# Token-shift mix rebuilt from a scaled ScalarE copy plus a VectorE add, with the mix, embed and rows steps re-slotted and the first statistics split off

A Trainium2 kernel in raw Bass, reviewed for correctness before it was run.

## The reference

~~~python
import numpy as np
import jax
import jax.numpy as jnp
def _softmax(x, axis=-1):
    return jax.nn.softmax(x, axis=axis)
def _gelu(x):
    return jax.nn.gelu(x, approximate=True)
def _silu(x):
    return jax.nn.silu(x)
def _sigmoid(x):
    return jax.nn.sigmoid(x)
def _layernorm(x, axis=-1, eps=1e-05):
    m = jnp.mean(x, axis=axis, keepdims=True)
    v = jnp.var(x, axis=axis, keepdims=True)
    return (x - m) / jnp.sqrt(v + eps)
def _scatter_add(tgt, idx, src, axis=0):
    return tgt.at[idx].add(src)
def _segment_sum(src, seg, n):
    return jax.ops.segment_sum(src, seg, n)
kernel_name = 'mk_lm_tower_d1_tok_ids1024_r4_b146a3'
def setup_inputs(seed: int=0):
    np.random.seed(seed)
    _w = jnp.asarray
    def _rec_inputs():
        import jax
        import jax.numpy as jnp
        _rk = jax.random.key(seed)
        x = jax.random.randint(jax.random.fold_in(_rk, 1), (128, 128), 0, 30522, jnp.int32)
        mask_BS_i1_0 = jnp.where(jnp.ones((128, 128), dtype=bool), 1, 0).astype(jnp.int32)
        return (x, mask_BS_i1_0)
    x, mask_BS_i1_0 = _rec_inputs()
    def _L0_tok_setup():
        import jax, jax.numpy as jnp
        import numpy as np
        VOCAB = 30522
        HIDDEN = 256
        MAX_POS = 128
        TYPE_VOCAB = 2
        EPS = 1e-12
        key = jax.random.key(seed)
        k1, k2, k3, k4, k5 = jax.random.split(key, 5)
        B, S = (128, 128)
        input_ids = jax.random.randint(k1, (B, S), 0, VOCAB, dtype=jnp.int64)
        token_type_ids = jax.random.randint(k2, (B, S), 0, TYPE_VOCAB, dtype=jnp.int64)
        word_emb = jax.random.normal(k3, (VOCAB, HIDDEN), dtype=jnp.float32) * 0.02
        word_emb = word_emb.at[0].set(0.0)
        pos_emb = jax.random.normal(k4, (MAX_POS, HIDDEN), dtype=jnp.float32) * 0.02
        type_emb = jax.random.normal(k5, (TYPE_VOCAB, HIDDEN), dtype=jnp.float32) * 0.02
        gamma = jnp.ones((HIDDEN,), dtype=jnp.float32)
        beta = jnp.zeros((HIDDEN,), dtype=jnp.float32)
        return {'input_ids': input_ids, 'token_type_ids': token_type_ids, 'word_emb': word_emb, 'pos_emb': pos_emb, 'type_emb': type_emb, 'gamma': gamma, 'beta': beta}
    _L0_tok_all = _L0_tok_setup()
    _L0_tok_in = {k: v for k, v in _L0_tok_all.items() if k in ('word_emb', 'pos_emb', 'type_emb', 'gamma', 'beta')}
    del _L0_tok_all
    def _L0_attn_setup():
        import jax, jax.numpy as jnp
        import numpy as np
        N_HEADS = 16
        MAX_DIST = 64
        key = jax.random.key(seed)
        ks = jax.random.split(key, 7)
        B, S, D = (16, 128, 256)
        hd = D // N_HEADS
        num_rel = 2 * MAX_DIST + 1
        s = 0.02
        return {'x': jax.random.normal(ks[0], (B, S, D), dtype=jnp.float32), 'Wq': jax.random.normal(ks[1], (D, D), dtype=jnp.float32) * s, 'Wk': jax.random.normal(ks[2], (D, D), dtype=jnp.float32) * s, 'Wv': jax.random.normal(ks[3], (D, D), dtype=jnp.float32) * s, 'Eq': jax.random.normal(ks[4], (num_rel, hd), dtype=jnp.float32) * s, 'Ek': jax.random.normal(ks[5], (num_rel, hd), dtype=jnp.float32) * s, 'Ev': jax.random.normal(ks[6], (num_rel, hd), dtype=jnp.float32) * s}
    _L0_attn_all = _L0_attn_setup()
    _L0_attn_in = {k: v for k, v in _L0_attn_all.items() if k in ('Wq', 'Wk', 'Wv', 'Eq', 'Ek', 'Ev')}
    del _L0_attn_all
    def _L0_ffn_setup():
        import jax, jax.numpy as jnp
        import numpy as np
        DIM = 256
        def _reference_tuple_inner(x, W_r, W_k, W_v, mu_r, mu_k):
            B, T, C = x.shape
            x_prev = jnp.concatenate([jnp.zeros((B, 1, C), x.dtype), x[:, :-1, :]], axis=1)
            xr = mu_r * x + (1.0 - mu_r) * x_prev
            xk = mu_k * x + (1.0 - mu_k) * x_prev
            r = jax.nn.sigmoid(jnp.einsum('btc,dc->btd', xr, W_r))
            k = jnp.einsum('btc,dc->btd', xk, W_k)
            k_act = jnp.square(jax.nn.relu(k))
            out = r * jnp.einsum('btc,dc->btd', k_act, W_v)
            new_state = x[:, -1, :]
            return (out, new_state)
        key = jax.random.key(seed)
        ks = jax.random.split(key, 6)
        B, T, C = (8, 512, DIM)
        x = jax.random.normal(ks[0], (B, T, C), dtype=jnp.float32)
        s = 1.0 / np.sqrt(C)
        W_r = jax.random.uniform(ks[1], (C, C), jnp.float32, -s, s)
        W_k = jax.random.uniform(ks[2], (C, C), jnp.float32, -s, s)
        W_v = jax.random.uniform(ks[3], (C, C), jnp.float32, -s, s)
        mu_r = jax.random.uniform(ks[4], (C,), jnp.float32)
        mu_k = jax.random.uniform(ks[5], (C,), jnp.float32)
        return {'x': x, 'W_r': W_r, 'W_k': W_k, 'W_v': W_v, 'mu_r': mu_r, 'mu_k': mu_k}
    _L0_ffn_all = _L0_ffn_setup()
    _L0_ffn_in = {k: v for k, v in _L0_ffn_all.items() if k in ('W_r', 'W_k', 'W_v', 'mu_r', 'mu_k')}
    del _L0_ffn_all
    return {'x': x, 'mask_BS_i1_0': mask_BS_i1_0, 'L0_tok_word_emb': _L0_tok_in['word_emb'], 'L0_tok_pos_emb': _L0_tok_in['pos_emb'], 'L0_tok_type_emb': _L0_tok_in['type_emb'], 'L0_tok_gamma': _L0_tok_in['gamma'], 'L0_tok_beta': _L0_tok_in['beta'], 'L0_attn_Wq': _L0_attn_in['Wq'], 'L0_attn_Wk': _L0_attn_in['Wk'], 'L0_attn_Wv': _L0_attn_in['Wv'], 'L0_attn_Eq': _L0_attn_in['Eq'], 'L0_attn_Ek': _L0_attn_in['Ek'], 'L0_attn_Ev': _L0_attn_in['Ev'], 'L0_ffn_W_r': _L0_ffn_in['W_r'], 'L0_ffn_W_k': _L0_ffn_in['W_k'], 'L0_ffn_W_v': _L0_ffn_in['W_v'], 'L0_ffn_mu_r': _L0_ffn_in['mu_r'], 'L0_ffn_mu_k': _L0_ffn_in['mu_k']}
def reference(x, mask_BS_i1_0, L0_tok_word_emb, L0_tok_pos_emb, L0_tok_type_emb, L0_tok_gamma, L0_tok_beta, L0_attn_Wq, L0_attn_Wk, L0_attn_Wv, L0_attn_Eq, L0_attn_Ek, L0_attn_Ev, L0_ffn_W_r, L0_ffn_W_k, L0_ffn_W_v, L0_ffn_mu_r, L0_ffn_mu_k):
    import jax
    import jax.numpy as jnp
    def _L0_tok_ref(input_ids, token_type_ids, word_emb, pos_emb, type_emb, gamma, beta):
        import jax, jax.numpy as jnp
        import numpy as np
        VOCAB = 30522
        HIDDEN = 256
        MAX_POS = 128
        TYPE_VOCAB = 2
        EPS = 1e-12
        B, S = input_ids.shape
        pos = pos_emb[:S][None, :, :]
        x = word_emb[input_ids] + pos + type_emb[token_type_ids]
        mu = jnp.mean(x, axis=-1, keepdims=True)
        var = jnp.mean(jnp.square(x - mu), axis=-1, keepdims=True)
        y = (x - mu) * jax.lax.rsqrt(var + EPS) * gamma + beta
        return y
    def _L0_attn_ref(x, Wq, Wk, Wv, Eq, Ek, Ev):
        import jax, jax.numpy as jnp
        import numpy as np
        N_HEADS = 16
        MAX_DIST = 64
        B, S, D = x.shape
        H = N_HEADS
        hd = D // H
        r = jnp.arange(S)
        rel = jnp.clip(r[:, None] - r[None, :], -MAX_DIST, MAX_DIST) + MAX_DIST
        def proj(W):
            return jnp.einsum('bsd,de->bse', x, W).reshape(B, S, H, hd).transpose(0, 2, 1, 3)
        q, k, v = (proj(Wq), proj(Wk), proj(Wv))
        a_q = Eq[rel]
        a_k = Ek[rel]
        a_v = Ev[rel]
        content = jnp.einsum('bhld,bhmd->bhlm', q, k)
        rel_k = jnp.einsum('bhld,lmd->bhlm', q, a_k)
        rel_q = jnp.einsum('bhmd,lmd->bhlm', k, a_q)
        pos_pos = jnp.einsum('lmd,lmd->lm', a_q, a_k)
        scale = 1.0 / hd ** 0.5
        logits = (content + rel_k + rel_q + pos_pos) * scale
        attn = jax.nn.softmax(logits, axis=-1)
        out = jnp.einsum('bhlm,bhmd->bhld', attn, v) + jnp.einsum('bhlm,lmd->bhld', attn, a_v)
        return out.transpose(0, 2, 1, 3).reshape(B, S, D)
    def _L0_ffn_ref(x, W_r, W_k, W_v, mu_r, mu_k):
        import jax, jax.numpy as jnp
        import numpy as np
        DIM = 256
        def _reference_tuple_inner(x, W_r, W_k, W_v, mu_r, mu_k):
            B, T, C = x.shape
            x_prev = jnp.concatenate([jnp.zeros((B, 1, C), x.dtype), x[:, :-1, :]], axis=1)
            xr = mu_r * x + (1.0 - mu_r) * x_prev
            xk = mu_k * x + (1.0 - mu_k) * x_prev
            r = jax.nn.sigmoid(jnp.einsum('btc,dc->btd', xr, W_r))
            k = jnp.einsum('btc,dc->btd', xk, W_k)
            k_act = jnp.square(jax.nn.relu(k))
            out = r * jnp.einsum('btc,dc->btd', k_act, W_v)
            new_state = x[:, -1, :]
            return (out, new_state)
        return _reference_tuple_inner(x, W_r, W_k, W_v, mu_r, mu_k)[0]
    h = _L0_tok_ref(x, mask_BS_i1_0, L0_tok_word_emb, L0_tok_pos_emb, L0_tok_type_emb, L0_tok_gamma, L0_tok_beta)
    h = h + _L0_attn_ref(_layernorm(h, axis=-1), L0_attn_Wq, L0_attn_Wk, L0_attn_Wv, L0_attn_Eq, L0_attn_Ek, L0_attn_Ev)
    h = h + _L0_ffn_ref(_layernorm(h, axis=-1), L0_ffn_W_r, L0_ffn_W_k, L0_ffn_W_v, L0_ffn_mu_r, L0_ffn_mu_k)
    return h
_drawn_inputs = setup_inputs
def setup_inputs(seed=0):
    import zlib
    import numpy as np
    out = dict(_drawn_inputs(seed))
    spreads = {'L0_tok_gamma': (1.0, 0.2), 'L0_tok_beta': (0.0, 0.1)}
    factors = {'L0_attn_Wq': 8.0,
     'L0_attn_Wk': 8.0,
     'L0_attn_Eq': 8.0,
     'L0_attn_Ek': 8.0,
     'L0_attn_Ev': 8.0,
     'L0_ffn_mu_r': 6.897}
    for name, (base, spread) in spreads.items():
        noise = np.random.default_rng([zlib.crc32(name.encode()), seed]).standard_normal(out[name].shape)
        drawn = base * np.exp(spread * noise) if base else spread * noise
        out[name] = jnp.asarray(drawn.astype(out[name].dtype))
    for name, factor in factors.items():
        out[name] = (out[name] * factor).astype(out[name].dtype)
    return out
~~~

## The kernel before

This version passed the check below.

Parts that the change does not touch are left out, as marked.

~~~python
import concourse.bass as bass
from concourse import mybir
from contextlib import ExitStack
fp32 = mybir.dt.float32
bf16 = mybir.dt.bfloat16
i32 = mybir.dt.int32
ALU = mybir.AluOpType
ACT = mybir.ActivationFunctionType
P = 128
B, S, D = 128, 128, 256
H, HD = 16, 16
R = 64
GB = 4
NG = B // GB
TOK = GB * S
HB = H * GB
CT = D // P
NPART = 3
SLOTS = 6
TW = 2 * S - 1
VW = HD + 1
Q_PART = (0, 0, 0, 1, 1, 2)
K_PART = (0, 1, 2, 0, 1, 0)
KR = SLOTS * HD
KR1 = KR + NPART
RC = 8
NRC = S // RC
LAG = 4
RQ_ON_SCALAR = (3, 6, 9, 10, 11, 14)
SCALE = 1.0 / HD ** 0.5
LOWEST = -3.4028234e38
EPS_EMBED, EPS_NORM = 1e-12, 1e-5
def tower_kernel(nc, ids, types, word, pos, typ, gamma, beta, wq, wk, wv, eq, ek, ev,
                 wr_t, wk_t, wv_t, mu_r, mu_k, out):
    ctx = ExitStack()
    with ctx:
        def sb(name, shape, dt=fp32):
            return ctx.enter_context(nc.sbuf_tensor(name, shape, dt))
        def sem(name):
            return ctx.enter_context(nc.semaphore(name))
# ... lines 41 to 47 left out
        rows = sb("rows", [P, GB * D])
        mrows = sb("mrows", [P, GB * D])
        normT = sb("normT", [P, CT * GB * (S + 1)])
        parts = sb("parts", [P, NPART * CT * TOK], bf16)
        pv = sb("pv", [P, TOK])
        ot = sb("ot", [P, HB * VW])
        orel = sb("orel", [P, HD * HB])
        xrk = sb("xrk", [P, 2 * CT * TOK])
        xr, xk = xrk[:, 0:CT * TOK], xrk[:, CT * TOK:]
        kact = xr
        oav = xrk
        avt = sb("avt", [P, S * HD])
        ekw = sb("ekw", [P, TW], bf16)
        eqw = sb("eqw", [P, TW], bf16)
        w_q, w_k, w_v, w_r, w_fk, w_fv = (sb(n, [P, CT * D]) for n in
                                          ("w_q", "w_k", "w_v", "w_r", "w_fk", "w_fv"))
        ident = sb("ident", [P, P])
        pos0 = sb("pos0", [P, D])
        dtype_ = sb("dtype_", [P, D])
        gam = sb("gam", [P, D])
        bet = sb("bet", [P, D])
        mur = sb("mur", [P, CT])
        muk = sb("muk", [P, CT])
        neghalf = sb("neghalf", [P, GB])
        idt = sb("idt", [P, GB], i32)
        tyt = sb("tyt", [P, GB], i32)
        tyf = sb("tyf", [P, GB])
        bn = [sb(f"bn{i}", [P, GB * 6]) for i in range(3)]
        mv = [sb(f"mv{i}", [P, GB * 2]) for i in range(3)]
        rstd = [sb(f"rstd{i}", [P, GB]) for i in range(3)]
        mx = sb("mx", [P, HB])
        rden = sb("rden", [P, HB])
        ekf = rk[0:HD, 0:TW]
        ekr = rk[0:HD, TW:2 * TW]
        eqf = rk[0:HD, 2 * TW:3 * TW]
        prod = rk[0:HD, 3 * TW:4 * TW]
        rest = rk[0:HD, 4 * TW:5 * TW]
        ones = rk[0:HD, 5 * TW:5 * TW + 1]
        pp = rk[0:1, 6 * TW:7 * TW]
        k_tab = qs[0][0:HD, 0:NPART * TW]
        q_tab = qs[1][0:HD, 0:NPART * TW]
        pp_tab = ks[0][0:1, 0:NPART * TW]
        ps = [ctx.enter_context(nc.psum_tensor(f"ps{i}", [P, 512], fp32)) for i in range(8)]
        ev_wide = nc.dram_tensor("ev_wide", [TW, HD], fp32, kind="Internal")
        q_dram = nc.dram_tensor("q_dram", [NPART, D, TOK], bf16, kind="Internal").ap()
        k_dram = nc.dram_tensor("k_dram", [NPART, D, TOK], bf16, kind="Internal").ap()
        o_dram = nc.dram_tensor("o_dram", [S, HD, HB], fp32, kind="Internal").ap()
# ... lines 95 to 124 left out
        normed = [sem(f"normed{i}") for i in range(3)]
        scaled = sem("scaled")
        h_ready = sem("h_ready")
        part0 = sem("part0")
        part1 = sem("part1")
        part2 = sem("part2")
        q_out = [sem(f"q_out{e}") for e in range(CT)]
        k_out = [sem(f"k_out{e}") for e in range(CT)]
        q_in = sem("q_in")
        k_in = sem("k_in")
        centred = sem("centred")
        exp_done = sem("exp_done")
        oav_out = sem("oav_out")
        orel_in = sem("orel_in")
        rden_ready = sem("rden_ready")
        o_sum = sem("o_sum")
        h2_ready = sem("h2_ready")
        o_norm = sem("o_norm")
        diff_ready = sem("diff_ready")
        mixed = sem("mixed")
        squared = sem("squared")
        gated = sem("gated")
        result = sem("result")
        stored = sem("stored")
        passed = sem("passed")
        N_CONST = 16 * (6 + 5 + 2 + 2 + 1)
        N_SETUP_G = 5
        N_SETUP_V = 4 + 3 + 3 * 5 + 1 + 2 + 2
        EPS = (EPS_EMBED, EPS_NORM, EPS_NORM)
        USES = (12, 12, 17, 17, 9, 9)
        AV_BANK = (4, 5, 2, 3)
        EMBED_USES = ("t0", "t1", "q0", "q1", "k0", "k1", "v0", "v1")
        MIX_USES = ("t0", "t1", "r0", "r1", "k0", "k1", "v0", "v1")
        def n_rel(g, bank, c):
            return g * USES[bank] + c // 2
        def n_logit(g, u):
            return g * USES[2] + NRC // 2 + u // 2
        def n_probT(g, u):
            return g * USES[4] + u // 2
        def n_pv(g, q):
            return g * USES[0] + NRC // 2 + q
        def n_av(g, c):
            return (g + 1) * USES[AV_BANK[c]] - 1
        def n_embed(g, use):
            return g * len(EMBED_USES) + EMBED_USES.index(use)
        def n_mix(g, use):
            return g * len(MIX_USES) + MIX_USES.index(use)
        def rk_bank(c):
            return (0, 2)[c % 2]
        def rq_bank(c):
            return (1, 3)[c % 2]
        def past(g, n=1):
            return not isinstance(g, int) or g >= n
        def apart(eng):
            eng.sem_inc(passed, 1)
        MIX_AT = ((9, "combine"), (9, "residual"), (15, "stats2"), (16, "root2"), (16, "apply2"),
                  (16, "turn2", 0), (17, "turn2_out", 0), (17, "turn2", 1), (18, "turn2_out", 1),
                  (18, "diff"), (19, "mix_r"), (20, "mix_k"),
                  (20, "gate", 0), (21, "gate_out", 0), (22, "gate", 1), (23, "gate_out", 1),
                  (25, "key", 0), (26, "key_out", 0), (27, "square", 0), (28, "key", 1), (29, "key_out", 1),
                  (30, "square", 1),
                  (31, "value", 0), (32, "value_out", 0), (33, "value", 1), (34, "value_out", 1), (35, "store"))
        VALUES_AT = ((2, "v", 0), (4, "v_out", 0), (5, "v", 1), (7, "v_out", 1))
        EMBED_AT = ((4, "apply0"), (10, "gamma"), (16, "beta"), (17, "stats1"), (18, "root1"), (19, "apply1"),
                    (21, "turn1", 0), (22, "turn1_out", 0), (22, "turn1", 1), (23, "turn1_out", 1),
                    (23, "q", 0), (24, "q_out", 0), (25, "q_parts", 0), (24, "q", 1), (25, "q_out", 1), (26, "q_parts", 1),
                    (26, "k", 0), (27, "k_out", 0), (28, "k_parts", 0), (27, "k", 1), (28, "k_out", 1), (29, "k_parts", 1))
        ROWS_AT = ((28, "fetch"), (30, "gather", 0), (32, "gather", 1), (33, "gather", 2), (34, "gather", 3),
                   (36, "position"), (38, "type"), (40, "root0"))
        STEPS_AT = dict(mix=MIX_AT, values=VALUES_AT, embed=EMBED_AT, rows=ROWS_AT)
        AHEAD = {x[1]: d for what, d in (("mix", -1), ("values", 0), ("embed", 1), ("rows", 2)) for x in STEPS_AT[what]}
        PRODUCTS = ("turn2", "gate", "key", "value", "turn1", "q", "k", "v")
        def order(*kinds):
            attend = "attend" in kinds
            steps = []
            for slot in range(NRC + H + LAG + 5):
                here = [tuple(x) for kind, steps_at in STEPS_AT.items() for at, *x in steps_at
                        if kind in kinds and at == slot]
                u = slot - NRC
                v, c = u - LAG, u - LAG - H
                if attend and u >= 0:
                    if u % 2 and 3 <= u < H + 3:
                        steps.append(("exp", (u - 3) // 2))
                    if 0 < u <= H:
                        steps.append(("centre", u - 1))
                    if 0 < v <= H:
                        steps.append(("prob_out", v - 1))
# ... lines 212 to 233 left out
        def run(steps, table, g):
            for name, *arg in steps:
                if name in table:
                    d = AHEAD.get(name, 0)
                    table[name](g[0] + d, (g[1] + d) % 2, *arg)
        def pipeline(eng, table):
            everything = order("rows", "embed", "values", "attend", "mix")
            run(order("rows"), table, (-2, 0))
# ... lines 242 to 252 left out
        def _(sp):
            def load(dst, src):
                sp.dma_start(dst, src).then_inc(const_in, 16)
            for dst, src in ((w_q, wq), (w_k, wk), (w_v, wv), (w_r, wr_t), (w_fk, wk_t), (w_fv, wv_t)):
                load(dst[:, :].rearrange("p (c n) -> p c n", c=CT), src.rearrange("(c p) n -> p c n", p=P))
# ... lines 258 to 271 left out
            load(avt[:, :], bass.AP(ev_wide, 0, [[HD, P], [1, S * HD]]))
            sp.wait_ge(setup_v, N_SETUP_V)
            for s in range(SLOTS):
                sp.dma_start(ekw[s * HD:(s + 1) * HD, :], k_tab[:, K_PART[s] * TW:(K_PART[s] + 1) * TW]).then_inc(slots_in, 16)
# ... lines 276 to 278 left out
            sp.wait_ge(slots_in, 16 * (2 * SLOTS + NPART))
            def fetch(g, par):
                if past(g):
                    sp.wait_ge(words_in, 16 * GB * g)
# ... lines 283 to 287 left out
            def parts_to_dram(g, e, dram, n_parts, out_done, in_done):
# ... lines 289 to 292 left out
                sp.dma_start(dram.rearrange("k (c p) t -> c p k t", p=P)[e],
                             parts3[:, :, e * TOK:(e + 1) * TOK]).then_inc(out_done[e], 16)
            def parts_to_slots(g, dram, slots, part_of, out_done, in_done):
                for e in range(CT):
                    sp.wait_ge(out_done[e], 16 * (g + 1))
                for s in range(SLOTS):
                    sp.dma_start(slots[s * HD:(s + 1) * HD, :].rearrange("p (n t) -> p n t", t=TOK),
                                 dram[part_of[s]].rearrange("(n d) t -> d n t", d=HD)).then_inc(in_done, 16)
            def q_parts(g, par, e):
                parts_to_dram(g, e, q_dram, 4 * g + e + 1, q_out, q_in)
                if e == 1:
                    parts_to_slots(g, q_dram, qs[par], Q_PART, q_out, q_in)
            def k_parts(g, par, e):
                parts_to_dram(g, e, k_dram, 4 * g + 2 + e + 1, k_out, k_in)
                if e == 1:
                    parts_to_slots(g, k_dram, ks[par], K_PART, k_out, k_in)
            def weigh_rel_out(g, par, c):
                if c == 0 and past(g):
                    sp.wait_ge(orel_in, 16 * g)
# ... lines 312 to 334 left out
        def _(pool):
# ... lines 336 to 344 left out
            pool.wait_ge(const_in, N_CONST)
            pool.wait_ge(setup_v, N_SETUP_V)
            def inverse_root(kind, g):
                pool.wait_ge(meanvar[kind], GB * (g + 1))
                apart(pool)
                gps.tensor_scalar(rstd[kind][:, :], mv[kind][:, 1::2], EPS[kind], None, ALU.add).then_inc(eps_added[kind], 1)
                pool.wait_ge(eps_added[kind], g + 1)
                gps.tensor_tensor(rstd[kind][:, :], rstd[kind][:, :], neghalf[:, :], ALU.pow).then_inc(rstd_ready[kind], 1)
            rows3 = rows[:, :].rearrange("p (b n) -> p b n", b=GB)
            def gather(g, par, b):
                if b == 0:
                    pool.wait_ge(ids_in, 32 * (g + 1))
# ... lines 357 to 359 left out
                gps.indirect_dma_start(rows[:, b * D:(b + 1) * D], None, word,
                                       bass.IndirectOffsetOnAxis(ap=idt[:, b:b + 1], axis=0)).then_inc(words_in, 16)
            def position(g, par):
                pool.wait_ge(words_in, 16 * GB * (g + 1))
                gps.tensor_tensor(rows3, rows3, pos0[:, :].unsqueeze(1).broadcast_to([P, GB, D]), ALU.add)\
                   .then_inc(pos_added, 1)
            def gamma_(g, par):
# ... lines 367 to 369 left out
                h3 = h[par][:, :].rearrange("p (b n) -> p b n", b=GB)
                gps.tensor_tensor(h3, rows3, gam[:, :].unsqueeze(1).broadcast_to([P, GB, D]), ALU.mult).then_inc(scaled, 1)
            def beta_(g, par):
                pool.wait_ge(scaled, g + 1)
                h3 = h[par][:, :].rearrange("p (b n) -> p b n", b=GB)
                gps.tensor_tensor(h3, h3, bet[:, :].unsqueeze(1).broadcast_to([P, GB, D]), ALU.add).then_inc(h_ready, 1)
            def centre(g, par, u):
                pool.wait_ge(empty[2 + u % 2], n_logit(g, u) + 1)
                part = rq3[:, GB * u:GB * (u + 1), :]
                gps.tensor_tensor(part, part, mx[:, GB * u:GB * (u + 1)].unsqueeze(2).broadcast_to([P, GB, S]),
                                  ALU.subtract).then_inc(centred, 1)
            def residual(g, par):
                pool.wait_ge(o_norm, g + 1)
                gps.tensor_tensor(h2[:, :], h2[:, :], h[par][:, :], ALU.add).then_inc(h2_ready, 1)
            def square(g, par, e):
                pool.wait_ge(empty_m, n_mix(g, f"k{e}") + 1)
                t = kact[:, e * TOK:(e + 1) * TOK]
                gps.tensor_tensor(t, t, t, ALU.mult).then_inc(squared, 1)
            pipeline(pool, dict(gather=gather, position=position, root0=lambda g, par: inverse_root(0, g),
                                gamma=gamma_, beta=beta_, root1=lambda g, par: inverse_root(1, g), centre=centre,
                                residual=residual, root2=lambda g, par: inverse_root(2, g), square=square))
        @block.scalar
        def _(act):
            act.wait_ge(setup_g, N_SETUP_G)
            def copy(dst, src):
                return nc.scalar.activation(dst, src, ACT.Copy)
            def turned(c):
                return nT[:, c * GB:(c + 1) * GB, 1:S + 1]
            def turn1_out(g, par, c):
                act.wait_ge(full_e, n_embed(g, f"t{c}") + 1)
                if past(g, 2):
                    act.wait_ge(mixed, 2 * CT * (g - 1))
                copy(turned(c), ps[6][:, :].rearrange("p (b s) -> p b s", b=GB)).then_inc(empty_e, 1)
            def first_part(g, e, use, out_done, n_out):
                act.wait_ge(full_e, n_embed(g, use) + 1)
                if not isinstance(n_out, int) or n_out > 0:
                    act.wait_ge(out_done[e], n_out)
                copy(parts3[:, 0, e * TOK:(e + 1) * TOK], ps[6][:, :]).then_inc(part0, 1)
            def second_part(g, e, use):
                act.wait_ge(empty_e, n_embed(g, use) + 1)
                copy(parts3[:, 1, e * TOK:(e + 1) * TOK], rows[:, e * TOK:(e + 1) * TOK]).then_inc(part1, 1)
            def q_out_(g, par, e):
                first_part(g, e, f"q{e}", k_out, 16 * g)
            def q_parts(g, par, e):
                second_part(g, e, f"q{e}")
            def k_out_(g, par, e):
# ... lines 416 to 418 left out
            def v_out(g, par, i):
                act.wait_ge(full_e, n_embed(g, f"v{i}") + 1)
                copy(vx4[:, 2 * i:2 * i + 2, :, 0:HD],
                     ps[6][:, :].rearrange("p (b h d) -> p b h d", b=2, d=HD)).then_inc(empty_e, 1)
            def relative(g, par, c):
                bank = rk_bank(c)
                act.wait_ge(full[bank], n_rel(g, bank, c) + 1)
                copy(rk3[:, :, RC * c:RC * (c + 1)],
                     ps[bank][:, :].rearrange("p (l n) -> p n l", n=HB)).then_inc(empty[bank], 1)
                if c in RQ_ON_SCALAR:
                    bank = rq_bank(c)
                    act.wait_ge(full[bank], n_rel(g, bank, c) + 1)
                    copy(rq3[:, :, RC * c:RC * (c + 1)],
                         ps[bank][:, :].rearrange("p (m n) -> p n m", n=HB)).then_inc(empty[bank], 1)
            def exp(g, par, n):
                act.wait_ge(centred, H * g + 2 * n + 2)
                part = rq3[:, GB * 2 * n:GB * (2 * n + 2), :]
                nc.scalar.activation(part, part, ACT.Exp, scale=SCALE).then_inc(exp_done, 1)
            def prob_out(g, par, u):
                bank = 4 + u % 2
                act.wait_ge(full[bank], n_probT(g, u) + 1)
                copy(rk[:, TOK * u:TOK * (u + 1)], ps[bank][:, :]).then_inc(empty[bank], 1)
            def weigh_out(g, par, q):
                act.wait_ge(full[0], n_pv(g, q) + 1)
                act.wait_ge(full[1], n_pv(g, q))
                copy(pv[:, :], ps[0][:, :]).then_inc(empty[0], 1)
            def weigh_rel_out(g, par, c):
                if c % 2 == 0:
                    bank = AV_BANK[c]
                    act.wait_ge(full[bank], n_av(g, c) + 1)
                    copy(oav[:, 512 * c:512 * (c + 1)], ps[bank][:, :]).then_inc(empty[bank], 1)
            def turn2_out(g, par, c):
                act.wait_ge(full_m, n_mix(g, f"t{c}") + 1)
                copy(turned(c), ps[7][:, :].rearrange("p (b s) -> p b s", b=GB)).then_inc(empty_m, 1)
            def gate_out(g, par, i):
                act.wait_ge(mixed, 2 * CT * (g + 1))
                act.wait_ge(full_m, n_mix(g, f"r{i}") + 1)
                nc.scalar.activation(mrows[:, TOK * i:TOK * (i + 1)], ps[7][:, :], ACT.Tanh,
                                     scale=0.5).then_inc(empty_m, 1)
            def key_out(g, par, e):
                act.wait_ge(full_m, n_mix(g, f"k{e}") + 1)
                nc.scalar.activation(kact[:, e * TOK:(e + 1) * TOK], ps[7][:, :], ACT.Relu).then_inc(empty_m, 1)
            pipeline(act, dict(turn1_out=turn1_out, q_out=q_out_, q_parts=q_parts, k_out=k_out_, k_parts=k_parts,
                               v_out=v_out, relative=relative, exp=exp, prob_out=prob_out, weigh_out=weigh_out,
                               weigh_rel_out=weigh_rel_out, turn2_out=turn2_out, gate_out=gate_out, key_out=key_out))
        @block.vector
        def _(dve):
            vec = nc.vector
            done = [0]
            def link(ins):
                done[0] += 1
                ins.then_inc(setup_v, 1)
                dve.wait_ge(setup_v, done[0])
            def split_table(tab, x, left, rows):
                for n in range(NPART):
                    part = tab[:, n * TW:(n + 1) * TW]
                    link(vec.tensor_copy(part, x))
                    if n < NPART - 1:
                        link(vec.tensor_tensor(left, x, part, ALU.subtract))
                    x = left
            dve.wait_ge(const_in, N_CONST)
            for t in (ekf, eqf):
                link(vec.tensor_copy(t[:, 0:R - 1], t[:, R - 1:R].broadcast_to([HD, R - 1])))
                link(vec.tensor_copy(t[:, 3 * R:TW], t[:, 3 * R - 1:3 * R].broadcast_to([HD, R - 1])))
            link(vec.tensor_copy(ekr, ekf[:, ::-1]))
            link(vec.memset(ones, 1.0))
            link(vec.tensor_tensor(prod, ekf, eqf, ALU.mult))
            split_table(k_tab, ekr, rest, HD)
            split_table(q_tab, eqf, rest, HD)
            dve.wait_ge(pp_sum, 1)
            link(vec.tensor_copy(pp, ps[7][0:1, 0:TW]))
            split_table(pp_tab, pp, rest[0:1, :], 1)
            link(vec.tensor_tensor(pos0[:, :], pos0[:, :], rows[:, 0:D], ALU.add))
            link(vec.tensor_tensor(dtype_[:, :], rows[:, D:2 * D], rows[:, 0:D], ALU.subtract))
            for i in range(2):
                link(vec.memset(ks[i][KR:KR1, :], 1.0))
            assert done[0] == N_SETUP_V
            dve.wait_ge(setup_g, N_SETUP_G)
            def statistics(kind, g, src):
                for b in range(GB):
                    vec.bn_stats(bn[kind][:, 6 * b:6 * b + 6], src[:, b * D:(b + 1) * D]).then_inc(stats[kind], 1)
                for b in range(GB):
                    dve.wait_ge(stats[kind], GB * g + b + 1)
                    apart(dve)
                    vec.bn_aggr(mv[kind][:, 2 * b:2 * b + 2], bn[kind][:, 6 * b:6 * b + 6]).then_inc(meanvar[kind], 1)
            def normalise(kind, g, src, dst):
                dve.wait_ge(rstd_ready[kind], g + 1)
                for b in range(GB):
                    vec.tensor_scalar(dst[:, b * D:(b + 1) * D], src[:, b * D:(b + 1) * D],
                                      mv[kind][:, 2 * b:2 * b + 1], rstd[kind][:, b:b + 1],
                                      ALU.subtract, ALU.mult).then_inc(normed[kind], 1)
            def type_(g, par):
                dve.wait_ge(ids_in, 32 * (g + 1))
                vec.tensor_copy(tyf[:, :], tyt[:, :]).then_inc(tyf_ready, 1)
                dve.wait_ge(tyf_ready, g + 1)
                dve.wait_ge(pos_added, g + 1)
                for b in range(GB):
                    row = rows[:, b * D:(b + 1) * D]
                    vec.scalar_tensor_tensor(row, dtype_[:, :], tyf[:, b:b + 1], row, ALU.mult, ALU.add)\
                       .then_inc(x_ready, 1)
                dve.wait_ge(x_ready, GB * (g + 1))
                statistics(0, g, rows)
            def apply0(g, par):
                normalise(0, g, rows, rows)
            def stats1(g, par):
                dve.wait_ge(h_ready, g + 1)
                statistics(1, g, h[par])
            def apply1(g, par):
                normalise(1, g, h[par], rows)
            def left_over(g, e, n, use):
                dve.wait_ge(part0, 4 * g + 2 * n + e + 1)
                if n:
                    dve.wait_ge(part2, 4 * g + e + 1)
                vec.tensor_tensor(rows[:, e * TOK:(e + 1) * TOK], ps[6][:, :],
                                  parts3[:, 0, e * TOK:(e + 1) * TOK], ALU.subtract).then_inc(empty_e, 1)
            def last_part(g, e, n):
                dve.wait_ge(part1, 4 * g + 2 * n + e + 1)
                vec.tensor_tensor(parts3[:, 2, e * TOK:(e + 1) * TOK], rows[:, e * TOK:(e + 1) * TOK],
                                  parts3[:, 1, e * TOK:(e + 1) * TOK], ALU.subtract).then_inc(part2, 1)
            def q_out_(g, par, e):
                left_over(g, e, 0, f"q{e}")
            def q_parts(g, par, e):
                last_part(g, e, 0)
            def k_out_(g, par, e):
# ... lines 543 to 551 left out
            def logits(g, par, u):
# ... lines 553 to 558 left out
                for b in range(GB):
                    n = GB * u + b
                    ins = vec.tensor_tensor_reduce(out=rq3[:, n, :], in0=ps[bank][:, b * S:(b + 1) * S],
                                                   in1=rq3[:, n, :], scale=1.0, scalar=LOWEST, op0=ALU.add,
                                                   op1=ALU.max, accum_out=mx[:, n:n + 1])
                ins.then_inc(empty[bank], 1)
            def turn_out(g, par, q):
                dve.wait_ge(full[1], n_pv(g, q) + 1)
                if q == 0 and past(g):
                    dve.wait_ge(o_sum, g)
                vec.tensor_copy(ot4[:, :, 4 * q:4 * q + 4, :],
                                ps[1][:, :].rearrange("p (b j c) -> p b j c", b=GB, j=4)[:, :, :, 0:VW])\
                   .then_inc(empty[1], 1)
            def weigh_rel_out(g, par, c):
                if c % 2:
                    bank = AV_BANK[c]
                    dve.wait_ge(full[bank], n_av(g, c) + 1)
                    vec.tensor_copy(oav[:, 512 * c:512 * (c + 1)], ps[bank][:, :]).then_inc(empty[bank], 1)
            def combine(g, par):
                dve.wait_ge(empty[1], USES[1] * (g + 1))
                vec.reciprocal(rden[:, :], ot3[:, :, HD]).then_inc(rden_ready, 1)
                dve.wait_ge(orel_in, 16 * (g + 1))
                vec.tensor_tensor(h2[:, :].rearrange("p (b h d) -> p b h d", b=GB, d=HD), ot4[:, :, :, 0:HD],
                                  orel[:, :].rearrange("p (d h b) -> p b h d", d=HD, b=GB), ALU.add)\
                   .then_inc(o_sum, 1)
                dve.wait_ge(o_sum, g + 1)
                dve.wait_ge(rden_ready, g + 1)
                n3 = h2[:, :].rearrange("p (n d) -> p n d", d=HD)
                vec.tensor_tensor(n3, n3, rden[:, :].unsqueeze(2).broadcast_to([P, HB, HD]), ALU.mult)\
                   .then_inc(o_norm, 1)
            def stats2(g, par):
                dve.wait_ge(h2_ready, g + 1)
                statistics(2, g, h2)
            def apply2(g, par):
                normalise(2, g, h2, mrows)
            def diff(g, par):
                dve.wait_ge(empty_m, n_mix(g, "t1") + 1)
                vec.tensor_tensor(mrows[:, :].rearrange("p (n s) -> p n s", s=S), nT[:, :, 1:S + 1], nT[:, :, 0:S],
                                  ALU.subtract).then_inc(diff_ready, 1)
            def mix_rows(g, dst, mu):
                dve.wait_ge(diff_ready, g + 1)
                for c in range(CT):
                    vec.scalar_tensor_tensor(
                        dst[:, c * TOK:(c + 1) * TOK].rearrange("p (b s) -> p b s", b=GB),
                        mrows[:, c * TOK:(c + 1) * TOK].rearrange("p (b s) -> p b s", b=GB), mu[:, c:c + 1],
                        nT[:, c * GB:(c + 1) * GB, 0:S], ALU.mult, ALU.add).then_inc(mixed, 1)
            def mix_r(g, par):
                mix_rows(g, xr, mur)
            def mix_k(g, par):
                mix_rows(g, xk, muk)
            def value_out(g, par, i):
                half = slice(TOK * i, TOK * (i + 1))
                dve.wait_ge(empty_m, n_mix(g, "r1") + 1)
                dve.wait_ge(full_m, n_mix(g, f"v{i}") + 1)
                vec.scalar_tensor_tensor(mrows[:, half], mrows[:, half], 1.0, ps[7][:, :], ALU.add, ALU.mult)\
                   .then_inc(empty_m, 1)
                dve.wait_ge(empty_m, n_mix(g, f"v{i}") + 1)
                vec.scalar_tensor_tensor(h2[:, half], mrows[:, half], 0.5, h2[:, half], ALU.mult, ALU.add)\
                   .then_inc(result, 1)
            pipeline(dve, dict(type=type_, apply0=apply0, stats1=stats1, apply1=apply1, q_out=q_out_, q_parts=q_parts,
                               k_out=k_out_, k_parts=k_parts, relative=relative, logits=logits, turn_out=turn_out,
                               weigh_rel_out=weigh_rel_out, combine=combine, stats2=stats2, apply2=apply2, diff=diff,
                               mix_r=mix_r, mix_k=mix_k, value_out=value_out))
        @block.tensor
        def _(pe):
            mm = nc.tensor.matmul
            pe.wait_ge(const_in, N_CONST)
            pe.wait_ge(setup_v, 4 + 3)
            mm(ps[7][0:1, 0:TW], ones, prod, start=True, stop=True).then_inc(pp_sum, 1)
            pe.wait_ge(setup_g, N_SETUP_G)
            pe.wait_ge(slots_in, 16 * (2 * SLOTS + NPART))
            def transpose(dst, src, **kw):
                return mm(dst, src, ident[:, :], is_transpose=True, **kw)
            def features(dst, src, c):
                for b in range(GB):
                    ins = transpose(dst[:, b * S:(b + 1) * S], src[:, b * D + c * P:b * D + (c + 1) * P],
                                    start=True, stop=True)
                return ins
            def tile_product(dst, w, e, src):
                for c in range(CT):
                    ins = mm(dst[:, :], w[:, c * D + e * P:c * D + (e + 1) * P], src(c), start=c == 0, stop=c == CT - 1)
                return ins
            def row_product(dst, w, i, src):
                for n in range(2):
                    for c in range(CT):
                        ins = mm(dst[:, n * D:(n + 1) * D], src(c, 2 * i + n), w[:, c * D:(c + 1) * D],
                                 start=c == 0, stop=c == CT - 1)
# ... lines 646 to 651 left out
            def project(g, w, e, use):
                pe.wait_ge(empty_e, n_embed(g, use))
                tile_product(ps[6], w, e, lambda c: nT[:, c * GB:(c + 1) * GB, 1:S + 1]).then_inc(full_e, 1)
            def q(g, par, e):
                project(g, w_q, e, f"q{e}")
            def k(g, par, e):
                project(g, w_k, e, f"k{e}")
            def v(g, par, i):
                pe.wait_ge(empty_e, n_embed(g, f"v{i}"))
                row_product(ps[6], w_v, i, lambda c, b: nT[:, c * GB + b, 1:S + 1]).then_inc(full_e, 1)
            def relative(g, par, c):
                if c == 0:
# ... lines 664 to 668 left out
                for i in range(RC):
                    l = RC * c + i
                    ins = mm(ps[bank][:, i * HB:(i + 1) * HB], ekw[0:KR, S - 1 - l:TW - l], qs3[par][0:KR, :, l],
                             start=True, stop=True)
                ins.then_inc(full[bank], 1)
                bank = rq_bank(c)
                if past(g) or c > 1:
                    pe.wait_ge(empty[bank], n_rel(g, bank, c))
                for i in range(RC):
                    m = RC * c + i
                    ins = mm(ps[bank][:, i * HB:(i + 1) * HB], eqw[0:KR1, S - 1 - m:TW - m], ks3[par][0:KR1, :, m],
                             start=True, stop=True)
                ins.then_inc(full[bank], 1)
            def logits(g, par, u):
                bank = 2 + u % 2
# ... lines 684 to 687 left out
                for b in range(GB):
# ... lines 689 to 691 left out
                    ins = transpose(dst, rk3[:, n, :], start=False, stop=True)
                ins.then_inc(full[bank], 1)
            def probT(g, par, u):
                bank = 4 + u % 2
# ... lines 696 to 698 left out
                for b in range(GB):
                    ins = transpose(ps[bank][:, b * S:(b + 1) * S], rq3[:, GB * u + b, :], start=True, stop=True)
                ins.then_inc(full[bank], 1)
            def weigh(g, par, q):
                for n in (4, 5):
# ... lines 704 to 707 left out
                for b in range(GB):
                    for j in range(4):
                        hd = 4 * q + j
                        ins = mm(ps[0][32 * j:32 * j + VW, b * S:(b + 1) * S], vx4[:, b, hd, :],
                                 rk3[:, GB * hd + b, :], start=True, stop=True, tile_position=(0, 32 * j))
                ins.then_inc(full[0], 1)
            def turn(g, par, q):
                pe.wait_ge(empty[0], n_pv(g, q) + 1)
                pe.wait_ge(empty[1], n_pv(g, q))
                for b in range(GB):
                    ins = transpose(ps[1][:, b * P:(b + 1) * P], pv[:, b * S:(b + 1) * S], start=True, stop=True)
                ins.then_inc(full[1], 1)
            def weigh_rel(g, par, c):
                bank = AV_BANK[c]
                pe.wait_ge(empty[bank], n_av(g, c))
                for i in range(8):
                    for j in range(4):
                        l = 32 * j + 8 * c + i
                        ins = mm(ps[bank][32 * j:32 * j + HD, i * HB:(i + 1) * HB], avt[:, (S - 1 - l) * HD:(S - l) * HD],
                                 rk3[:, :, l], start=True, stop=True, tile_position=(0, 32 * j))
                ins.then_inc(full[bank], 1)
            def turn2(g, par, c):
                pe.wait_ge(normed[2], GB * (g + 1))
                if isinstance(g, int) or c:
                    pe.wait_ge(empty_m, n_mix(g, f"t{c}"))
                features(ps[7], mrows, c).then_inc(full_m, 1)
            def gate(g, par, i):
                pe.wait_ge(mixed, 2 * CT * g + CT)
                pe.wait_ge(empty_m, n_mix(g, f"r{i}"))
                row_product(ps[7], w_r, i, lambda c, b: xr[:, c * TOK + b * S:c * TOK + (b + 1) * S])\
                    .then_inc(full_m, 1)
            def key(g, par, e):
                pe.wait_ge(mixed, 2 * CT * (g + 1))
                pe.wait_ge(empty_m, n_mix(g, f"k{e}"))
                tile_product(ps[7], w_fk, e, lambda c: xk[:, c * TOK:(c + 1) * TOK]).then_inc(full_m, 1)
            def value(g, par, i):
                pe.wait_ge(squared, CT * (g + 1))
                pe.wait_ge(empty_m, n_mix(g, f"v{i}"))
                row_product(ps[7], w_fv, i, lambda c, b: kact[:, c * TOK + b * S:c * TOK + (b + 1) * S])\
                    .then_inc(full_m, 1)
# ... lines 748 to 750 left out
_INS = ['ids', 'types', 'word', 'pos', 'typ', 'gamma', 'beta', 'wq', 'wk', 'wv', 'eq', 'ek', 'ev',
        'wr_t', 'wk_t', 'wv_t', 'mu_r', 'mu_k']
def kernel(**inputs):
# ... lines 754 to 767 left out
    for name in _INS:
        a = np.ascontiguousarray(data[name])
        arrays[f"in_{name}"] = a
        args.append(nc.dram_tensor(f"in_{name}", a.shape, mybir.dt.from_np(a.dtype), kind="ExternalInput").ap())
    out = nc.dram_tensor("out", (B, S, D), fp32, kind="ExternalOutput").ap()
# ... lines 773 to 776 left out
~~~

## The change

The change removes the separate difference pass of the token-shift mix. While ScalarE evacuates the transposed normalised rows from PSUM it also writes `mu * x` into `xr` and `xk`, and VectorE then adds `(1 - mu) * x_prev` in place, using coefficients `omur` and `omuk` prepared once in setup. `mrows` is no longer needed for the difference, so `gate_out` drops its wait on `mixed`. Several steps move to other slots, and the embedding statistics become their own step `stats0`, to even out the engines' load.

~~~diff
--- before.py
+++ after.py
@@ -67,8 +67,10 @@
         gam = sb("gam", [P, D])
         bet = sb("bet", [P, D])
         mur = sb("mur", [P, CT])
         muk = sb("muk", [P, CT])
+        omur = sb("omur", [P, CT])
+        omuk = sb("omuk", [P, CT])
         neghalf = sb("neghalf", [P, GB])
         idt = sb("idt", [P, GB], i32)
         tyt = sb("tyt", [P, GB], i32)
         tyf = sb("tyf", [P, GB])
@@ -139,18 +141,17 @@
         rden_ready = sem("rden_ready")
         o_sum = sem("o_sum")
         h2_ready = sem("h2_ready")
         o_norm = sem("o_norm")
-        diff_ready = sem("diff_ready")
         mixed = sem("mixed")
         squared = sem("squared")
         gated = sem("gated")
         result = sem("result")
         stored = sem("stored")
         passed = sem("passed")
         N_CONST = 16 * (6 + 5 + 2 + 2 + 1)
         N_SETUP_G = 5
-        N_SETUP_V = 4 + 3 + 3 * 5 + 1 + 2 + 2
+        N_SETUP_V = 4 + 3 + 3 * 5 + 1 + 2 + 2 + 2
         EPS = (EPS_EMBED, EPS_NORM, EPS_NORM)
         USES = (12, 12, 17, 17, 9, 9)
         AV_BANK = (4, 5, 2, 3)
         EMBED_USES = ("t0", "t1", "q0", "q1", "k0", "k1", "v0", "v1")
@@ -176,22 +177,22 @@
         def past(g, n=1):
             return not isinstance(g, int) or g >= n
         def apart(eng):
             eng.sem_inc(passed, 1)
-        MIX_AT = ((9, "combine"), (9, "residual"), (15, "stats2"), (16, "root2"), (16, "apply2"),
+        MIX_AT = ((8, "combine"), (8, "residual"), (15, "stats2"), (15, "root2"), (16, "apply2"),
                   (16, "turn2", 0), (17, "turn2_out", 0), (17, "turn2", 1), (18, "turn2_out", 1),
-                  (18, "diff"), (19, "mix_r"), (20, "mix_k"),
-                  (20, "gate", 0), (21, "gate_out", 0), (22, "gate", 1), (23, "gate_out", 1),
+                  (18, "mix_r"), (19, "mix_k"),
+                  (19, "gate", 0), (20, "gate_out", 0), (21, "gate", 1), (22, "gate_out", 1),
                   (25, "key", 0), (26, "key_out", 0), (27, "square", 0), (28, "key", 1), (29, "key_out", 1),
                   (30, "square", 1),
                   (31, "value", 0), (32, "value_out", 0), (33, "value", 1), (34, "value_out", 1), (35, "store"))
         VALUES_AT = ((2, "v", 0), (4, "v_out", 0), (5, "v", 1), (7, "v_out", 1))
-        EMBED_AT = ((4, "apply0"), (10, "gamma"), (16, "beta"), (17, "stats1"), (18, "root1"), (19, "apply1"),
+        EMBED_AT = ((4, "apply0"), (16, "gamma"), (17, "beta"), (18, "stats1"), (18, "root1"), (19, "apply1"),
                     (21, "turn1", 0), (22, "turn1_out", 0), (22, "turn1", 1), (23, "turn1_out", 1),
                     (23, "q", 0), (24, "q_out", 0), (25, "q_parts", 0), (24, "q", 1), (25, "q_out", 1), (26, "q_parts", 1),
                     (26, "k", 0), (27, "k_out", 0), (28, "k_parts", 0), (27, "k", 1), (28, "k_out", 1), (29, "k_parts", 1))
-        ROWS_AT = ((28, "fetch"), (30, "gather", 0), (32, "gather", 1), (33, "gather", 2), (34, "gather", 3),
-                   (36, "position"), (38, "type"), (40, "root0"))
+        ROWS_AT = ((28, "fetch"), (30, "gather", 0), (31, "gather", 1), (33, "gather", 2), (34, "gather", 3),
+                   (36, "position"), (37, "type"), (39, "stats0"), (40, "root0"))
         STEPS_AT = dict(mix=MIX_AT, values=VALUES_AT, embed=EMBED_AT, rows=ROWS_AT)
         AHEAD = {x[1]: d for what, d in (("mix", -1), ("values", 0), ("embed", 1), ("rows", 2)) for x in STEPS_AT[what]}
         PRODUCTS = ("turn2", "gate", "key", "value", "turn1", "q", "k", "v")
         def order(*kinds):
@@ -448,11 +449,13 @@
                     act.wait_ge(full[bank], n_av(g, c) + 1)
                     copy(oav[:, 512 * c:512 * (c + 1)], ps[bank][:, :]).then_inc(empty[bank], 1)
             def turn2_out(g, par, c):
                 act.wait_ge(full_m, n_mix(g, f"t{c}") + 1)
-                copy(turned(c), ps[7][:, :].rearrange("p (b s) -> p b s", b=GB)).then_inc(empty_m, 1)
+                copy(turned(c), ps[7][:, :].rearrange("p (b s) -> p b s", b=GB))
+                for dst, mu in ((xr, mur), (xk, muk)):
+                    ins = nc.scalar.activation(dst[:, c * TOK:(c + 1) * TOK], ps[7][:, :], ACT.Copy, scale=mu[:, c:c + 1])
+                ins.then_inc(empty_m, 1)
             def gate_out(g, par, i):
-                act.wait_ge(mixed, 2 * CT * (g + 1))
                 act.wait_ge(full_m, n_mix(g, f"r{i}") + 1)
                 nc.scalar.activation(mrows[:, TOK * i:TOK * (i + 1)], ps[7][:, :], ACT.Tanh,
                                      scale=0.5).then_inc(empty_m, 1)
             def key_out(g, par, e):
@@ -489,8 +492,10 @@
             link(vec.tensor_copy(pp, ps[7][0:1, 0:TW]))
             split_table(pp_tab, pp, rest[0:1, :], 1)
             link(vec.tensor_tensor(pos0[:, :], pos0[:, :], rows[:, 0:D], ALU.add))
             link(vec.tensor_tensor(dtype_[:, :], rows[:, D:2 * D], rows[:, 0:D], ALU.subtract))
+            for one_less, mu in ((omur, mur), (omuk, muk)):
+                link(vec.tensor_scalar(one_less[:, :], mu[:, :], -1.0, 1.0, ALU.mult, ALU.add))
             for i in range(2):
                 link(vec.memset(ks[i][KR:KR1, :], 1.0))
             assert done[0] == N_SETUP_V
             dve.wait_ge(setup_g, N_SETUP_G)
@@ -515,8 +520,9 @@
                 for b in range(GB):
                     row = rows[:, b * D:(b + 1) * D]
                     vec.scalar_tensor_tensor(row, dtype_[:, :], tyf[:, b:b + 1], row, ALU.mult, ALU.add)\
                        .then_inc(x_ready, 1)
+            def stats0(g, par):
                 dve.wait_ge(x_ready, GB * (g + 1))
                 statistics(0, g, rows)
             def apply0(g, par):
                 normalise(0, g, rows, rows)
@@ -590,23 +596,18 @@
                 dve.wait_ge(h2_ready, g + 1)
                 statistics(2, g, h2)
             def apply2(g, par):
                 normalise(2, g, h2, mrows)
-            def diff(g, par):
-                dve.wait_ge(empty_m, n_mix(g, "t1") + 1)
-                vec.tensor_tensor(mrows[:, :].rearrange("p (n s) -> p n s", s=S), nT[:, :, 1:S + 1], nT[:, :, 0:S],
-                                  ALU.subtract).then_inc(diff_ready, 1)
-            def mix_rows(g, dst, mu):
-                dve.wait_ge(diff_ready, g + 1)
+            def mix_rows(g, dst, one_less):
                 for c in range(CT):
-                    vec.scalar_tensor_tensor(
-                        dst[:, c * TOK:(c + 1) * TOK].rearrange("p (b s) -> p b s", b=GB),
-                        mrows[:, c * TOK:(c + 1) * TOK].rearrange("p (b s) -> p b s", b=GB), mu[:, c:c + 1],
-                        nT[:, c * GB:(c + 1) * GB, 0:S], ALU.mult, ALU.add).then_inc(mixed, 1)
+                    dve.wait_ge(empty_m, n_mix(g, f"t{c}") + 1)
+                    row = dst[:, c * TOK:(c + 1) * TOK].rearrange("p (b s) -> p b s", b=GB)
+                    vec.scalar_tensor_tensor(row, nT[:, c * GB:(c + 1) * GB, 0:S], one_less[:, c:c + 1], row,
+                                             ALU.mult, ALU.add).then_inc(mixed, 1)
             def mix_r(g, par):
-                mix_rows(g, xr, mur)
+                mix_rows(g, xr, omur)
             def mix_k(g, par):
-                mix_rows(g, xk, muk)
+                mix_rows(g, xk, omuk)
             def value_out(g, par, i):
                 half = slice(TOK * i, TOK * (i + 1))
                 dve.wait_ge(empty_m, n_mix(g, "r1") + 1)
                 dve.wait_ge(full_m, n_mix(g, f"v{i}") + 1)
@@ -614,11 +615,11 @@
                    .then_inc(empty_m, 1)
                 dve.wait_ge(empty_m, n_mix(g, f"v{i}") + 1)
                 vec.scalar_tensor_tensor(h2[:, half], mrows[:, half], 0.5, h2[:, half], ALU.mult, ALU.add)\
                    .then_inc(result, 1)
-            pipeline(dve, dict(type=type_, apply0=apply0, stats1=stats1, apply1=apply1, q_out=q_out_, q_parts=q_parts,
+            pipeline(dve, dict(type=type_, stats0=stats0, apply0=apply0, stats1=stats1, apply1=apply1, q_out=q_out_, q_parts=q_parts,
                                k_out=k_out_, k_parts=k_parts, relative=relative, logits=logits, turn_out=turn_out,
-                               weigh_rel_out=weigh_rel_out, combine=combine, stats2=stats2, apply2=apply2, diff=diff,
+                               weigh_rel_out=weigh_rel_out, combine=combine, stats2=stats2, apply2=apply2,
                                mix_r=mix_r, mix_k=mix_k, value_out=value_out))
         @block.tensor
         def _(pe):
             mm = nc.tensor.matmul
~~~

## The check

The check is the build for the chip, then a run in the instruction-level simulator with its race detector on. The run must end, and the outputs must be finite and agree with the reference within bounds. The ways it can end:

A. it passes
B. a data race: two accesses to the same memory (SBUF, PSUM or DRAM) that nothing orders, a PSUM bank conflict among them
C. a semaphore race: a wait that different increments can meet, or an increment or clear that is not ordered with a wait and can change what the wait sees
D. deadlock or hang: instructions wait on each other for ever, whether the build finds the cycle, the simulator stops, or the run times out
E. NaN or inf turns up in an output or on the way
F. wrong values: finite, but they differ from the reference by more than the check allows
G. a read of memory that was never written or still holds another tile's data, or an access out of bounds
H. the build refuses the kernel: no space, an operand or instruction that the hardware rules do not allow, or a check of the builder such as low-precision accumulation
I. the chip stops the program with an error

## The review, before the run

**`xrk` (`xr`, `xk`, `kact`, `oav`), least trusted.** ScalarE now writes `xr` and `xk` in `turn2_out`, where VectorE used to. The same bytes held `oav`, which a DMA reads.
- ScalarE has no direct wait on that DMA. The chain is `dve.wait_ge(orel_in, 16 * (g + 1))` in `combine`, then `normed[2]`, PE's `pe.wait_ge(normed[2], GB * (g + 1))`, then `full_m`, which `turn2_out` waits for.
- This needs `orel_in` to follow the reads of `oav`. The SP lines are not shown, but the old VectorE writes relied on the same fact.
- At the other end, `weigh_rel` follows `value` and `key` in PE order, so `oav` is not refilled early.
- `key_out` overwrites `xr` only after PE has run `gate` and waited for all of `mixed`.

**Completion of three activations.** Only the last one increments `empty_m`. VectorE's `logits` already signals four writes through the last of them, and ScalarE also finishes in order. The count stays one per use, so `MIX_USES` still gives 8 per group. `ps[7]` is released only after its third read.

**`mix_rows` waits.** For group m, t0 gives 8m+1 and t1 gives 8m+2. The earlier 8m came from `value_out`, which precedes `normed[2]` on VectorE, so the increments are serial. `mixed` still rises by 2·CT = 4 per group. `gate` needs 4m+2, which is exactly `mix_r`; `key` needs 4m+4.

**`nT`.** `mix_rows` reads columns 0:S after `empty_m`. `turn1_out` for group m+2 waits for `2 * CT * (g - 1)` = 4(m+1), so both mixes are done before it overwrites. Column 0 is never rewritten.

**`mrows`.** Its remaining reader before `gate_out` is PE's `features`. PE issues that before `gate`, and `gate_out` waits for `full_m` of `r{i}`. Dropping the `mixed` wait is sound.

**`mur`/`muk` on ScalarE.** ScalarE waits only for `setup_g` directly, but `full_m` comes from PE, which waited for `const_in, N_CONST`.

**Setup count.** 4+3+15+1+2+2+2 = 29 links, matching `N_SETUP_V`. PE's early wait for 7 is unaffected, because the new links come later.

**Slots and deadlock.** There are 41 slots, 0 to 40, so `stats0` at 39 and `root0` at 40 both run.
- Mix chain: `stats2` 15, `root2` 15, `apply2` 16, `turn2` 16/17, `turn2_out` 17/18, `mix_r` 18, `gate` 19, `gate_out` 20, `gate` 21, `gate_out` 22.
- Embed chain: `gamma` 16, `beta` 17, `stats1` 18, `root1` 18, `apply1` 19, `turn1` 21.
- Each wait looks to an earlier slot, or to another engine in the same slot with no path back. `exp` 0 at 19 needs two centres, the second at 18.
- `gamma` still follows `residual` on Pool and waits for its `h2_ready`, so `h[par]` is free. `rows` is untouched between `apply0` at 4 and `gamma` at 16, and between `type` at 37 and `stats0` at 39.
- `AHEAD` takes `stats0` from `ROWS_AT`, with offset 2.

**Space.** Counting visible tensors, and sizing the hidden ones (`h`, `h2`, `rk`, `rq`, `qs`, `ks`, `vx`) from their uses, gives about 211,996 bytes per partition. The Trainium skill's SBUF page leaves about 208 KiB, 212,992 bytes. The two new tensors add 16 bytes, or 128 if each is padded to 64. Even with every tensor padded to 64 the sum is about 212,800. It is tight but fits.

**Operands and layout.** The ScalarE page allows a `[128,1]` pointer scale. `mu[:, c:c+1]` matches feature c·128+p, and the PSUM columns (b s) match `xr[:, c*TOK + b*S ...]`. `scalar_tensor_tensor` gives `x_prev * (1 - mu) + mu * x`, the reference's form. fp32 is ample even with `mu_r` near 6.9.

Chances: A 88, B 4, C 1, D 2, E 0.5, F 1.5, G 0.5, H 2, I 0.5.

Forecast: A.

## The result

The version passed the check.

## Which parts matter

Each of these was run through the same check:

- the change without its part at lines 143 to 152 (from `diff_ready = sem("diff_ready")`) of the kernel before: was refused by the build ("AssertionError:  /   line 775, in kernel: tower_kernel(nc, *args, out.rearrange("(g b) s n -> g s b n", b=GB)) /   line 468, in tower_kernel: @block.vector")
- the change without its part at lines 192 to 454 (from `ROWS_AT = ((28, "fetch"), (30, "gather", 0), (32, "gather", 1), (33, "`) of the kernel before: deadlocked ("DeadlockException: Deadlock detected! / simulate(): machine quiescent with 27 timeline(s) still parked — deadlock: /   core 0 I-1118: parked on SemWait { wait: SyncWait { sync_type: semaphore, id: 118, ant_name: Some("full_e"), wait_mode: sem_ge_imm, wait_value: Some(1), wait_reg: None }, receive_overhead_ns: 8 }")

## Why

**What the runs decide.** The whole change passed with the race detector on. Two runs with a part left out show that two pieces of its bookkeeping are needed.

**Setup count.** The new `omur`/`omuk` loop adds two `link` calls. The total becomes 4+3+15+1+2+2+2 = 29, which `N_SETUP_V = 4 + 3 + 3 * 5 + 1 + 2 + 2 + 2` matches. With that part left out the constant stays at 27, and the build stopped with an `AssertionError` inside `@block.vector`. The message prints no condition; `assert done[0] == N_SETUP_V` is the assert printed in that block, and 29 against 27 fits it.

**`stats0` and its slot.** `type_` no longer computes the statistics, so `(39, "stats0")` in `ROWS_AT` is what makes VectorE run them. In the run without the part that starts at `ROWS_AT`, the function stays in VectorE's table but no schedule entry names it. Reading in code order:
- VectorE's next step after `type_` that concerns group 0's rows is `apply0`, which waits on `rstd_ready[0]`.
- Pool reaches `root0` before it could raise that semaphore, and waits in `pool.wait_ge(meanvar[kind], GB * (g + 1))` for 4.
- The instructions that raise `meanvar[0]` are in the step that is never issued. It is a missing producer, not a cycle.

ScalarE's `turn1_out` for group 0 comes later and waits for `n_embed(0, "t0") + 1` = 1. The report shows a wait on `full_e` for 1, which agrees. The report prints one of 27 parked timelines; the rest of the chain is read from the code. That part also held the `turn2_out` and `gate_out` edits, so the run says nothing separate about them.

**`turn2_out` to `mix_rows`.** ScalarE writes `nT`, `xr` and `xk`, then only the last activation does `ins.then_inc(empty_m, 1)`. VectorE waits `empty_m, n_mix(g, f"t{c}") + 1`, which is 8g+1 and 8g+2, before it reads `nT` and updates `xr` or `xk` in place. The count stays at eight uses of `ps[7]` per group. Incrementing on all three activations would have raised `empty_m` early and shifted every later threshold (not run).

**`ps[7]`.** It is now read three times. PE writes the second transpose only after `pe.wait_ge(empty_m, n_mix(g, f"t{c}"))`, so after the third read. In the loop the first transpose skips this wait. It is covered by `normed[2]`, since VectorE's `value_out` waits for its own `empty_m` before VectorE goes on to `apply2`.

**Early writes into `xrk`.** The buffer also serves as `oav` and `kact`. ScalarE's write follows `orel_in` in `combine`, then `normed[2]`, then PE's `full_m`. `key_out` may overwrite `xr` because PE runs `gate` before `key`, and `key` waits for `mixed` at 4g+4. The SP lines that tie `orel_in` to the reads of `oav` are left out above; the pass supports them.

**`mrows`.** `diff` no longer reuses it, so within a group the reads that `gate_out` must follow are PE's transposes. PE issues them before `gate`, and `gate_out` waits for `gate`'s `full_m`. Had `diff` stayed, dropping the `mixed` wait would have let Tanh overwrite rows still being mixed (not run).

**Values.** `mu * x + (1 - mu) * x_prev` is the reference's form, in fp32.

**Not settled.** No run isolates the dropped `mixed` wait, the single increment or the moved mix and embed slots. Whether the change is faster is not shown.

## On a chip

The ordering of three ScalarE writes to different buffers rests on one increment on the last. The Trainium skill's PSUM page says ScalarE's queue is strict FIFO and that engine-attached updates fire on completion, but nothing shown measures that the two earlier activations' writes have landed by then. A simulator pass leaves that open for the chip.

## The review in hindsight

The forecast of A was right. The step that decided it was following `xr` and `xk` through the whole chain, from `orel_in` through `normed[2]` and `full_m` to ScalarE, and then checking that `empty_m` still rises once per use with `mix_rows` at 8m+1 and 8m+2.

Two of its short checks turned out to be the ones the left-out runs bear on: "29 links, matching `N_SETUP_V`", and "There are 41 slots, 0 to 40, so `stats0` at 39 and `root0` at 40 both run".

One step was thinner than its wording. "Each wait looks to an earlier slot, or to another engine in the same slot with no path back" is stated for every wait, while only some are listed. The pass shows that the run did not hang, not that every wait has that shape.

## What to carry to other kernels

When a step is split off in a schedule driven by tables, check that the new name stands in both the engine's function table and the slot table; in the run without the `ROWS_AT` part, the missing slot entry meant a producer that was never issued and a hang. When setup gains instructions counted by a semaphore, recount the total that the other engines wait for. When one engine takes over another's writes, recheck every earlier reader and writer of those buffers, and recount the increments per use against each wait that counts them.
